# A change to a kernel

A Trainium2 kernel in raw Bass. Each change is traced through the code before it is run; then its result is given, and at the end why.

## The inputs

From the reference program:

~~~python
kernel_name = 'mk_flamingo_gated_d1_seqx_r4_e9f7d0'
~~~

The reference program's inputs, by name, type and shape:

~~~text
x: float32 [4, 512, 256]
ctx_1024: float32 [4, 512, 256]
mask_Bx1xSxS2_ik1: int32 [4, 1, 512, 512]
g_xattn: float32 [1]
g_ffn: float32 [1]
L0_xattn_adj: float32 [512, 512]
L0_xattn_Wq: float32 [256, 256]
L0_xattn_bq: float32 [256]
L0_xattn_Wk: float32 [256, 256]
L0_xattn_bk: float32 [256]
L0_xattn_Wv: float32 [256, 256]
L0_xattn_bv: float32 [256]
L0_xattn_Wo: float32 [256, 256]
L0_xattn_bo: float32 [256]
L0_ffn_gate_w: float32 [8, 256]
L0_ffn_w1: float32 [8, 256, 1024]
L0_ffn_b1: float32 [8, 1024]
L0_ffn_w2: float32 [8, 1024, 256]
L0_ffn_b2: float32 [8, 256]
~~~

## The kernel

This version passes the check below. Parts that the changes do not touch are left out, as marked.

~~~python
from contextlib import ExitStack
import concourse.bass as bass
from concourse import mybir
ALU = mybir.AluOpType
ACT = mybir.ActivationFunctionType
AX = mybir.AxisListType
F32 = mybir.dt.float32
BF16 = mybir.dt.bfloat16
I32 = mybir.dt.int32
ds = bass.ds
P = 128
EPS = 1e-5
SHUT = 1e28
BIG = 3e38
K_PARTS = (3, 3, 2)
PAIRS = sum(K_PARTS)
def build(nc, x, ctx_in, mask, g_xattn, g_ffn, adj, Wq, bq, Wk, bk, Wv, bv, Wo, bo,
          gate_w, w1, b1, w2, b2, out):
    B, S, E = x.shape
    X, _, DFF = w1.shape
    D = P // PAIRS
    H = E // D
    QT = S // P
    EC = E // P
    FC = DFF // P
    TOK = B * S
    NT = TOK // P
    SLOTS = NT + X - 1
    SLOTS_R = SLOTS + SLOTS % 2
    KNOWN = TOK - TOK // B
# ... lines 31 to 37 left out
    NG = H // HG
    QH = 2
    GROUPS = QH * NG
    QPG = QT // QH
    TPG = QPG * HG
    TILES = GROUPS * TPG
# ... lines 44 to 48 left out
    NS = 3
    NTB = 2
    LT = 4
# ... lines 52 to 55 left out
    FIRST_ACT = (5, PAIRS, 0, 0)
# ... lines 57 to 68 left out
    PRO = ["Wq", "Wk", "small", "next x", "next x", "next ctx", "next ctx", "next q", "next k", "next q", "next k",
           "Wv", "Wo", "gate"]
    PRE = len(PRO)
    FIRST_NEXT = PRO.index("next x")
# ... lines 73 to 75 left out
    USES = sorted([(10, "values", 0), (11, "values", 1)] + TAIL_A
                  + [(12, "next x", 0), (14, "next x", 1), (17, "next ctx", 0), (19, "next ctx", 1),
                     (21, "next q", 0), (26, "next k", 0), (30, "next q", 1), (35, "next k", 1)]
                  + [(45, "heads", 2), (46, "heads", 3), (50, "turn", 2), (52, "turn", 3), (53, "out", 2),
                     (56, "out", 3), (61, "normed", 2), (63, "gate", (2,)), (64, "normed", 3),
                     (66, "gate", (3,))], key=lambda use: use[0])
    LAST_USES = sorted([(10, "values", 0), (11, "values", 1), (13, "heads", 0), (14, "heads", 1), (16, "turn", 0),
                        (18, "turn", 1), (20, "out", 0), (22, "out", 1), (27, "normed", 0), (29, "normed", 1),
                        (31, "gate", (0, 1)), (39, "rank", 0), (45, "heads", 2), (46, "heads", 3), (48, "turn", 2),
                        (50, "turn", 3), (52, "out", 2), (54, "out", 3), (59, "normed", 2), (61, "gate", (2,)),
                        (62, "normed", 3), (64, "gate", (3,))], key=lambda use: use[0])
    NEXT_USES = [(k, w, a) for k, w, a in USES if w.startswith("next")]
    ACT_AT, VE_AT, ACT_QK_AT, VE_QK_AT = 1, 1, 2, 3
    OUT_STATS_AT = VE_AT + 1
    OUT_RSTD = ({32: 0, 36: 1, 56: 2, 59: 3}, {23: 0, 25: 1, 55: 2, 57: 3})
    ROW_STEPS = ({36: 0, 39: 1, 59: 2, 63: 3}, {25: 0, 27: 1, 57: 2, 59: 3})
    SHIFT_STEP, EXP_STEP, PICK_STEPS = (45, 33), (46, 34), ((47, 48, 49), (35, 36, 37))
    STATS_STEPS, RSTD_STEP, NORM_STEPS = (61, 62, 64, 65), 66, (67, 69, 71, 73)
    CAST_STEPS = {n + VE_QK_AT + 1: (i, w, a) for i, (n, w, a) in enumerate(USES)
                  if w in ("next q", "next k")}
# ... lines 96 to 102 stand in the diff
    WV_STEP, WO_STEP, GATE_STEP, FIRST_NORM_STEPS = 2, 4, 6, (2, 3, 4, 5)
    assert min(USES)[0] >= LAG and max(USES)[0] + 3 < LAG + TILES
    PER = len(USES)
    LAST_SHIFT = len(LAST_USES) - PER
    assert PER % 2 == 0 and len(NEXT_USES) == NEXT
    def at_step(uses, n):
        return [(i, w, a) for i, (k, w, a) in enumerate(uses) if k == n]
    def ready(b, i):
        return b * PER + (PRE + i + 1)
    def free(b, i):
        return b * (PER // 2) + (PRE + i) // 2
    def first_next(j):
        return FIRST_NEXT + j - PRE
    def setup_at(what):
        return PRO.index(what) - PRE
    with ExitStack() as st:
        def sb(name, shape, dt=F32):
            return st.enter_context(nc.sbuf_tensor(name, shape, dt))
        def sem(name):
            return st.enter_context(nc.semaphore(name))
# ... lines 123 to 145 left out
        ident = sb("ident", [P, P])
# ... lines 147 to 168 left out
        zrow = atT[0:1, 0].rearrange("p c q -> p (c q)")
# ... lines 170 to 189 left out
        empty = sb("empty", [P, TOK * X // P, 2], I32)
# ... lines 191 to 199 left out
        ones = sb("ones", [P, P], BF16)
# ... lines 201 to 215 left out
        bank = [st.enter_context(nc.psum_tensor(f"bank{i}", [P, 512], F32)) for i in range(8)]
        sc_bank, tr_bank, pv_bank, sp_bank = bank[0:NS], bank[NS:NS + NTB], bank[5], bank[6:8]
        x1_d = nc.dram_tensor("x1_d", [TOK + 1, E], F32, kind="Internal").ap()
        xn_d = nc.dram_tensor("xn_d", [TOK + 1, E], F32, kind="Internal").ap()
        slot_d = nc.dram_tensor("slot_d", [X * TOK + P, 2], I32, kind="Internal").ap()
        x_v = x.rearrange("b (t p) e -> b p t e", p=P)
        c_v = ctx_in.rearrange("b (t p) e -> b p t e", p=P)
        m_v = mask.rearrange("b o (t p) s -> b p (o t) s", p=P)
        adj_v = adj.rearrange("(t p) s -> p t s", p=P)
        xt_v = x.rearrange("b (t p) e -> (b t) p e", p=P)
        out_v = out.rearrange("b s e -> (b s) e")
        w1_v = w1.rearrange("x (k p) f -> x p k f", p=P)
        (s_small, s_gatew, s_bcast, s_x, s_ctx, s_mask, s_const, s_m, s_stat, s_mv, s_rstd,
         s_xn, s_p0, s_rest, s_p1, s_parts, s_stack, s_adjm, s_penal, s_v, s_score,
         s_xT, s_masked, s_shact, s_shpool, s_trans, s_cact, s_abs, s_pv, s_osb, s_tg, s_vinit) = [
            sem(n) for n in (
                "small", "gatew", "bcast", "x", "ctx", "mask", "const", "m", "stat", "mv",
                "rstd", "xn", "p0", "rest", "p1", "parts", "stack", "adjm", "penal", "v",
                "score", "xT", "masked", "shact", "shpool", "trans", "cact", "abs", "pv", "osb", "tg", "vinit")]
# ... lines 235 to 241 stand in the diff
        s_md = [sem("md0"), sem("md1")]
        (t_rinv, t_attn, t_atT, t_x1, t_stat, t_mv, t_rstd, t_row, t_x2T, t_rowfree, r_dve, t_ones) = [
            sem("t_" + n) for n in (
                "rinv", "attn", "atT", "x1", "stat", "mv", "rstd", "row", "x2T", "rowfree", "r_dve", "ones")]
        (r_exp, r_sub, r_oh, r_pair, r_scat, r_free, r_ids, r_init, r_eid, r_w2,
         r_b2, r_mx, r_st, r_wt) = [sem("r_" + n) for n in (
             "exp", "sub", "oh", "pair", "scat", "free", "ids", "init", "eid",
             "w2", "b2", "mx", "st", "wt")]
        r_slots = [sem("r_slots0"), sem("r_slots1")]
        (f_xt, f_xgT, f_h, f_hT, f_y, f_tmp, f_out, f_gi, f_xi, f_si) = [
            sem("f_" + n) for n in ("xt", "xgT", "h", "hT", "y", "tmp", "out", "gi", "xi", "si")]
        e_dve, e_eid, e_slots, e_idx = (sem("e_" + n) for n in ("dve", "eid", "slots", "idx"))
        e_w1 = [sem(f"e_w1{u}") for u in range(len(ew1))]
        e_row, e_x1 = ([sem(f"e_{n}{u}") for u in range(EROWS)] for n in ("row", "x1"))
        e_sc = [sem(f"e_sc{u}") for u in range(EOUT)]
        f_w1 = [sem("f_w1_0"), sem("f_w1_1")]
        f_row = [sem("f_row0"), sem("f_row1")]
        f_x1 = [sem("f_x1_0"), sem("f_x1_1")]
        f_sc = [sem("f_sc0"), sem("f_sc1")]
        def xg_bank(u):
            return bank[0][:, u * E:(u + 1) * E]
        def h_bank(u, c):
            return bank[1 + 2 * u + c // 4][:, (c % 4) * P:(c % 4 + 1) * P]
        def y_bank(u):
# ... lines 266 to 272 stand in the diff
        FIRST = 16 * 2 * PAIRS
        STACKED = NQ * FIRST
        def place_of(h):
            m, near = divmod(h, H // EC)
            return near * EC + m
        def stack_in(eng, par, t, g, m0, m1, ranks, done):
            pairs = [(q, k) for q, n in enumerate(K_PARTS) for k in range(n)]
            for rank in ranks:
                a = pairs[rank][t]
                eng.dma_start(
                    stack[rank:P:PAIRS, par, t, g * HG * EC:(g + 1) * HG * EC].rearrange(
                        "p o (h m) s -> p (o h) m s", m=EC)[:, :, m0:m1].rearrange("p h m s -> p h (m s)"),
                    parts[g * (P // NQ):(g + 1) * (P // NQ), t, a, m0:m1].rearrange("p m s -> p (m s)")).then_inc(done, 16)
        def tile_of(n):
            g, r = divmod(n % TILES, TPG)
            qh, hg = divmod(g, NG)
            q2, j = divmod(r, HG)
            return g, qh * QPG + q2, q2, hg * HG + j, j
        @block.sync
        def _(sp):
# ... lines 293 to 300 left out
            sp.dma_start(rowsq[0:EC], bq.rearrange("(c p) -> c p", p=P)).then_inc(s_small, 16)
            sp.dma_start(rowsq[EC:2 * EC], bk.rearrange("(c p) -> c p", p=P)).then_inc(s_small, 16)
            sp.dma_start(maski[:], m_v[0]).then_inc(s_mask, 16)
            sp.dma_start(adjr[:], adj_v).then_inc(s_adj, 16)
            load_w(2)
            load_w(3)
            sp.dma_start(gate_r, gate_w).then_inc(s_gatew, 16)
            for dst, src in ((bvb[:], bv), (bob[:], bo)):
                sp.dma_start(dst, src.rearrange("(o e) -> o e", o=1).to_broadcast([P, E])).then_inc(s_bcast, 16)
            for n, g in enumerate((g_xattn, g_ffn)):
                sp.dma_start(gr[:, n:n + 1], g.rearrange("(o e) -> o e", o=1).to_broadcast([P, 1])).then_inc(s_bcast, 16)
            sp.wait_ge(s_xT, 2)
            sp.dma_start(xin[:], x_v[1]).then_inc(s_x, 16)
            sp.wait_ge(s_xT, 4)
            sp.dma_start(cin[:], c_v[1]).then_inc(s_ctx, 16)
            for m in range(EC):
                for g in range(NQ):
                    for t in range(2):
# ... lines 319 to 324 stand in the diff
                u = k % 2
                sp.wait_ge(t_row, b * 4 + k + 1)
                sp.dma_start(x1_d[ds((t + u) * P, P), :], rows[:, u, 0:E]).then_inc(t_out[u], 16)
                sp.dma_start(xn_d[ds((t + u) * P, P), :], rows[:, u, E:2 * E]).then_inc(t_out[u], 16)
            def next_xres(b, nxt, k):
                sp.wait_ge(t_x1, b * 4 + k + 1)
                if nxt is not None:
                    load_xres(nxt + k % 2, k % 2)
            def rows_free(b, k):
                for u in range(2):
                    sp.wait_ge(t_out[u], b * 64 + (16 * k + 32))
                    sp.wait_ge(t_x2T, b * 4 + k + u + 1)
                    sp.sem_inc(t_rowfree, 1)
            def tail_pair(b, t, k, nxt):
                for u in range(2):
                    next_xres(b, nxt, k + u)
                for u in range(2):
                    rows_out(b, t, k + u)
# ... lines 343 to 351 left out
            for b in range(B - 1):
# ... lines 353 to 363 left out
                for side in range(2):
                    sp.wait_ge(s_parts, (b + 1) * 4 + 3 + side)
                    for g in range(NQ):
                        stack_in(sp, par, side, g, 0, EC, range(PAIRS), s_stack)
# ... lines 368 to 376 left out
            sp.dma_start(b2b, b2.rearrange("(o x) e -> o (x e)", o=1).to_broadcast([P, X * E]).rearrange(
# ... lines 378 to 385 left out
            for s in range(EARLY):
                at = sp.value_load(base_i[0:1, s:s + 1], min_val=0, max_val=X * TOK)
# ... lines 388 to 397 left out
            sp.wait_ge(s_pv, B * GROUPS)
# ... lines 399 to 405 left out
            def load_slots(j, v, after=None):
                at = sp.value_load(base_i[0:1, ds(j + EARLY, 1)], min_val=0, max_val=X * TOK)
# ... lines 408 to 430 left out
        @block.gpsimd
        def _(po):
            po.memset(ident[:], 0.0).then_inc(s_const, 1)
            po.memset(ones[:], 1.0).then_inc(s_const, 1)
# ... lines 435 to 437 left out
            po.affine_select(out=ident[:], in_=ident[:], compare_op=ALU.not_equal, fill=1.0, base=0,
# ... lines 439 to 449 left out
            po.affine_select(out=ltri[:], in_=ones[:], compare_op=ALU.is_gt, fill=0.0, base=0,
# ... lines 451 to 461 left out
                n += 2
            numbers(seven[:], X, -1, X)
            numbers(region[:], X, TOK, 0)
            numbers(region0[:], X, TOK, 0)
            numbers(thr[:], NT, P, 0)
            numbers(slotn[:], SLOTS_R, 1, 0)
            po.memset(live[:, 0:1], 0.0).then_inc(s_const, 1)
            po.memset(live[:, 1:], 1.0).then_inc(s_const, 1)
            po.memset(dead[:, 0:1], 1e6).then_inc(s_const, 1)
            po.memset(dead[:, 1:], 0.0).then_inc(s_const, 1)
            po.memset(o_sb[:, :, 1, :], 1.0).then_inc(t_ones, 1)
            po.memset(logit[:], 0.0).then_inc(t_ones, 1)
            po.memset(empty[:, :, 0], TOK).then_inc(r_init, 1)
            po.memset(empty[:, :, 1], 0).then_inc(r_init, 1)
            po.memset(zrow, 0.0).then_inc(r_init, 1)
            po.wait_ge(r_init, 3)
            po.dma_start(slot_d[0:X * TOK].rearrange("(p s) a -> p s a", p=P), empty[:]).then_inc(r_fill, 16)
# ... lines 479 to 484 stand in the diff
                                 ).then_inc(s_adjm, 1)
            def cast(b, i, t, m):
                wait_apart(po, s_md[i % 2], free(b, i) + 1)
                po.tensor_copy(parts[:, t, 1, m], rest[:]).then_inc(s_p1, 1)
            def split(t, m, nxt):
                po.wait_ge(s_p1, nxt * 4 + (2 * m + t + 1))
                po.tensor_tensor(parts[:, t, 2, m], rest[:], parts[:, t, 1, m], ALU.subtract).then_inc(s_parts, 1)
            po.wait_ge(s_adj, 16)
            for qt in range(QT // 2):
                mask(0, qt)
            norm(1)
            def tail_rstd(b, k):
                u = k % 2
                wait_apart(po, t_mv, b * 4 + k + 1)
                po.tensor_scalar(mv2[:, u, 1:2], mv2[:, u, 1:2], EPS, None, ALU.add).then_inc(t_eps, 1)
                po.wait_ge(t_eps, b * 4 + k + 1)
                po.tensor_tensor(rstd2[:, u:u + 1], mv2[:, u, 1:2], minus_half[:, 0:1],
# ... lines 502 to 507 left out
            def to_slots(t):
                po.indirect_dma_start(slot_d, bass.IndirectOffsetOnAxis(ap=posi[:, t:t + 1], axis=0),
                                      pair[:, t], None, bounds_check=X * TOK - 1,
                                      oob_is_err=False).then_inc(r_scat, 16)
            def slots_written(b):
                po.wait_ge(r_scat, b * (16 * QT) + 16 * QT)
                po.sem_inc(r_free, 1)
# ... lines 515 to 518 left out
            def early_normed(s):
                if s >= EROWS:
                    wait_apart(po, f_xt, s - EROWS + 1)
                po.indirect_dma_start(erow[s % EROWS][1], None, xn_d,
                                      bass.IndirectOffsetOnAxis(ap=eidx[:, s:s + 1], axis=0)
                                      ).then_inc(e_row[s % EROWS], 16)
# ... lines 525 to 530 left out
            def early_scatter(s):
                wait_apart(po, f_out, s + 1)
                po.indirect_dma_start(out_v, bass.IndirectOffsetOnAxis(ap=eidx[:, s:s + 1], axis=0),
                                      eout[:, s % EOUT], None, bounds_check=TOK - 1,
                                      oob_is_err=False).then_inc(e_sc[s % EOUT], 16)
            def step(b, n, last=False):
                if (n < TILES or not last) and n % 8 not in ACT_SHIFTS:
                    m = n % TILES % NB
                    wait_apart(po, s_masked, b * TILES + n + 1)
                    po.tensor_scalar(prob[:, m], prob[:, m], -1.0, negmax[:, m:m + 1], ALU.mult, ALU.add
                                     ).then_inc(s_shpool, 1)
                if n in OUT_RSTD[last]:
                    tail_rstd(b, OUT_RSTD[last][n])
                if n == SLOT_STEPS[last][0]:
                    pairs(b)
                if n in SLOT_STEPS[last]:
                    to_slots(SLOT_STEPS[last].index(n))
                if n == SCATTERED_STEP[last]:
                    slots_written(b)
                if n in LATE_MASK_STEPS:
                    if b > 0 and LATE_MASK_STEPS[n] == QT // 2:
                        wait_apart(po, s_masked, b * TILES)
                    mask(b, LATE_MASK_STEPS[n])
# ... lines 554 to 559 stand in the diff
                if n in CAST_STEPS:
                    i, what, m = CAST_STEPS[n]
                    cast(b, i, int(what == "next k"), m)
                if n in SPLIT_STEPS:
                    i, what, m = SPLIT_STEPS[n]
                    split(int(what == "next k"), m, b + 1)
                if n in MASK_STEPS:
# ... lines 567 to 573 stand in the diff
                for n in range(LAG, LAG + TILES):
# ... lines 575 to 582 stand in the diff
            early_x(2)
            for k in range(2):
                tail_rstd(B, k)
            for s in range(EROWS, EARLY):
                early_normed(s)
            early_x(EROWS)
            pairs(B)
            for t in range(QT):
                to_slots(t)
            early_scatter(0)
            early_scatter(1)
            early_x(EROWS + 1)
            early_scatter(2)
            def gather_normed(j, i, v):
                wait_apart(po, r_slots[v], i * 16 + 16)
                po.tensor_copy(gidx[:, v:v + 1], slots[:, ds(j + EARLY, 1), 0]).then_inc(f_gi, 1)
                wait_apart(po, f_gi, j + 1)
                po.indirect_dma_start(rows[:, v, E:2 * E], None, xn_d,
# ... lines 601 to 610 left out
            def scatter(j, v):
                wait_apart(po, f_si, j + 1)
                po.indirect_dma_start(out_v, bass.IndirectOffsetOnAxis(ap=sidx[:, v:v + 1], axis=0),
                                      orow[:, v], None, bounds_check=TOK - 1,
                                      oob_is_err=False).then_inc(f_sc[v], 16)
            def scattered(i, v):
                po.wait_ge(f_sc[v], i * 16 + 16)
                po.sem_inc(f_free, 1)
# ... lines 619 to 638 left out
                hand_on(i * 2 + 2, i, 0, i + 2)
            hand_on(LATE - 3, (LATE - 4) // 2, 1, LATE // 2 - 1)
            for j in range(LATE - 2, LATE):
                hand_on(j, (j - 1) // 2, j % 2, None, more=False)
        @block.tensor
        def _(pe):
            def bank_free(b, i):
                k = PRE + i
                if b > 0 or k >= 2:
                    pe.wait_ge(s_md[k % 2], free(b, i))
                return sp_bank[k % 2]
            pe.wait_ge(s_const, 3)
            def turn_w(w, i):
                pe.wait_ge(s_wraw[w], 16)
                o = bank_free(0, i)
                for k in range(EC):
                    for m in range(EC):
# ... lines 656 to 664 stand in the diff
            turn_w(1, setup_at("Wk"))
            pe.wait_ge(s_small, 48)
            pe.wait_ge(s_perm, 1)
            nr, nq = X * FC, 2 * EC
            o = bank_free(0, setup_at("small"))
            pe.transpose(o[:, 0:nr], rowsm, ident[0:nr, 0:nr])
            pe.transpose(o[:, nr:nr + nq], rowsp.rearrange("c g d h -> c (g d h)"), ident[0:nq, 0:nq]).then_inc(s_m, 1)
            def turn_in(b, i, src, k):
                o = bank_free(b, i)
                for t in range(QT):
                    mm = pe.transpose(o[:, t * P:(t + 1) * P], src[:, t, k * P:(k + 1) * P], ident[:])
                mm.then_inc(s_m, 1)
            def project(b, i, w, src, m, k):
                o = bank_free(b, i) if k == 0 else sp_bank[i % 2]
                mm = pe.matmul(o[:], wT[:, w, k, m * P:(m + 1) * P], src[:, k],
                               start=k == 0, stop=k == EC - 1)
                if k == EC - 1:
                    mm.then_inc(s_m, 1)
            def next_use(b, i, what, k, nxt):
                if what == "next x":
# ... lines 685 to 687 left out
                if what == "next ctx":
# ... lines 689 to 691 left out
                if what == "next q":
# ... lines 693 to 695 left out
                if what == "next k":
# ... lines 697 to 699 left out
            def next_rest(b, i, what, k):
                if what == "next q":
                    project(b, i, 0, xT, k, 1)
                if what == "next k":
# ... lines 704 to 711 left out
            def tail_use(b, i, what, k):
                if what == "rank":
                    pe.wait_ge(r_oh, b + 1)
                    o = bank_free(b, i)
                    for t in range(QT):
                        pe.matmul(o[:, QT * X:(QT + 1) * X], ones[:], onehot[:, t], start=t == 0,
# ... lines 718 to 720 left out
                    for t in range(QT - 1):
                        for t2 in range(t + 1, QT):
                            mm = pe.matmul(o[:, t2 * X:(t2 + 1) * X], ones[:], onehot[:, t], start=False,
# ... lines 724 to 736 left out
                if what == "heads":
                    o = bank_free(b, i)
                    for a in range(NG):
                        mm = pe.transpose(o[:, a * P:(a + 1) * P], o_sb[:, a, int(k < 2), u * P:(u + 1) * P],
                                          ident[:])
                if what == "turn":
                    pe.wait_ge(t_attn, b * 4 + k + 1)
                    o = bank_free(b, i)
                    for c in range(EC):
                        mm = pe.transpose(o[:, c * P:(c + 1) * P], attn[:, u, c * P:(c + 1) * P], ident[:])
# ... lines 747 to 751 left out
                if what == "normed":
                    pe.wait_ge(t_row, b * 4 + k + 1)
                    o = bank_free(b, i)
                    for c in range(EC):
                        mm = pe.transpose(o[:, c * P:(c + 1) * P], rows[:, u, E + c * P:E + (c + 1) * P],
                                          ident[:])
# ... lines 758 to 766 left out
            def transposes(b, n):
# ... lines 768 to 773 left out
                for c in range(QT):
                    mm = pe.transpose(tr_bank[n % NTB][:, c * P:(c + 1) * P], prob[:, n % TILES % NB, c * P:(c + 1) * P],
                                      ident[:])
                mm.then_inc(s_trans, 1)
            def weigh(b, g, c):
                if c == 0:
                    pe.wait_ge(s_cact, b * TILES + TPG * (g + 1))
                    pe.wait_ge(s_osb, b * GROUPS + (g + 2))
                hg = g % NG
                for j in range(HG):
                    mm = pe.matmul(pv_bank[32 * j:32 * j + 32, (g % 2) * HALF:(g % 2 + 1) * HALF],
                                   vals[:, c, hg * HG + j, :], pt[:, g % 2, c, j, :],
                                   start=c == 0, stop=c == QT - 1)
                if c == QT - 1:
                    mm.then_inc(s_pv, 1)
            def step(b, n, uses, last=False):
                if n < TILES or not last:
                    if n < NG * TPG and n % TPG == 0 and b == 0:
                        pe.wait_ge(s_first[n // TPG], FIRST)
# ... lines 793 to 795 left out
                if LT <= n and (n < TILES + LT or not last):
                    transposes(b, n - LT)
                if n >= LP + TPG and (n - LP) % TPG in (0, 2):
                    g, c = divmod(n - LP - TPG, TPG)
                    if g == 0 and c == 0:
                        pe.wait_ge(s_v, b * 2 + 2)
                    weigh(b, g, c)
                    weigh(b, g, c + 1)
                for i, what, k in at_step(uses, n - 1):
                    if what.startswith("next"):
                        next_rest(b, i, what, k)
                for i, what, k in at_step(uses, n):
                    if what == "heads" and k == 2:
                        pe.wait_ge(s_osb, b * GROUPS + (NG + 2))
                    if what == "values":
                        values(b, i, k)
                    elif what.startswith("next"):
                        next_use(b, i, what, k, b + 1)
                    else:
                        tail_use(b, i, what, k)
            keep_busy(8)
            for j, (n, what, k) in enumerate(NEXT_USES):
                next_use(0, first_next(j), what, k, 0)
# ... lines 819 to 827 stand in the diff
                    turn_w(3, setup_at("Wo"))
                if n == GATE_STEP:
                    pe.wait_ge(s_gatew, 16)
                    o = bank_free(0, setup_at("gate"))
                    for k in range(EC):
                        mm = pe.transpose(o[:, k * X:(k + 1) * X], gate_r[:, k * P:(k + 1) * P], ident[0:X, 0:X])
                    mm.then_inc(s_m, 1)
            for b in range(B - 1):
                for n in range(LAG, LAG + TILES):
                    step(b, n, USES)
            def early_turn(s):
                pe.wait_ge(e_row[s % EROWS], 16 * (s // EROWS + 1))
                for k in range(EC):
                    mm = pe.transpose(xg_bank(s % 2)[:, k * P:(k + 1) * P],
                                      erow[s % EROWS][1][:, k * P:(k + 1) * P], ident[:])
                mm.then_inc(f_xt, 1)
            def early_hidden(s, half):
                u = s % 2
                w = s % len(ew1)
                if half == 0:
                    pe.wait_ge(e_w1[w], 16 * (s // len(ew1) + 1))
                    pe.wait_ge(f_xgT, s + 1)
                for c in range(half * FC // 2, (half + 1) * FC // 2):
                    for k in range(EC):
                        mm = pe.matmul(h_bank(u, c), ew1[w][:, k, c * P:(c + 1) * P], xgT[:, u, k],
                                       start=k == 0, stop=k == EC - 1)
                    mm.then_inc(f_h, 1)
            def early_y(s, half):
                u = s % 2
                e = pe.value_load(eid[0:1, s:s + 1], min_val=0, max_val=X - 1)
                if half == 0:
                    pe.wait_ge(f_tmp, s + (2 if s in (1, 2) else 1))
                    pe.wait_ge(r_w2, 16 * X)
                for c in range(half * FC // 2, (half + 1) * FC // 2):
                    pe.wait_ge(f_hT, s * FC + c + 1)
                    w = w2s[:, ds(e, 1), c, :].rearrange("p x e -> p (x e)")
                    mm = pe.matmul(early_y_bank(s), hT[:, u, c], w, start=c == 0, stop=c == FC - 1)
                if half == 1:
                    mm.then_inc(f_y, 1)
            def last_tail(what, k=0):
                i = next(i for i, (n, w, a) in enumerate(TAIL_A) if w == what and (what == "gate" or a == k))
# ... lines 869 to 879 stand in the diff
            last_tail("heads", 1)
            early_hidden(0, 1)
            early_turn(1)
            last_tail("turn", 0)
            last_tail("turn", 1)
            early_hidden(1, 0)
            last_tail("out", 0)
            last_tail("out", 1)
            early_hidden(1, 1)
            early_y(0, 0)
            early_y(0, 1)
            early_turn(2)
            last_tail("normed", 0)
            last_tail("normed", 1)
            early_hidden(2, 0)
            last_tail("gate")
            early_hidden(2, 1)
# ... lines 897 to 899 left out
            for s in range(2, EARLY):
                if s + 1 < EARLY:
                    early_turn(s + 1)
                for half in range(2):
                    early_y(s, half)
                if s + 1 < EARLY:
                    for half in range(2):
                        early_hidden(s + 1, half)
            def turn_rows(i, v):
                pe.wait_ge(f_row[v], i * 16 + 16)
                for k in range(EC):
                    mm = pe.transpose(xg_bank((v + EARLY) % 2)[:, k * P:(k + 1) * P], rows[:, v, E + k * P:E + (k + 1) * P],
                                      ident[:])
# ... lines 913 to 940 left out
        @block.scalar
        def _(act):
# ... lines 943 to 953 left out
            act.activation(rowsp.rearrange("c g d h -> c g h d"), rowsq.rearrange("c (g h d) -> c g h d", h=HG, d=D),
                           ACT.Copy).then_inc(s_perm, 1)
# ... lines 956 to 962 left out
            def next_use(b, i, what, k, nxt):
                o = sp_bank[i % 2]
                act.wait_ge(s_m, ready(b, i))
                if what in ("next x", "next ctx"):
                    dst = xT if what == "next x" else cT
                    act.activation(dst[:, k], o[:], ACT.Copy).then_inc(s_xT, 1)
                    act.wait_ge(s_xT, nxt * 4 + (1 if what == "next x" else 3) + k)
                    act.sem_inc(s_md[i % 2], 1)
                else:
                    t = int(what == "next k")
                    if nxt == 1:
                        for g in range(NG):
                            act.wait_ge(s_first[g], FIRST)
# ... lines 976 to 979 left out
            def tail_use(b, i, what, k):
# ... lines 981 to 987 left out
                act.sem_inc(s_md[i % 2], 1)
# ... lines 989 to 999 left out
            def step(b, n, uses, last=False):
                c = n - LE
                if 0 <= c and (c < TILES or not last):
                    g, qt, q2, h, j = tile_of(c)
                    act.wait_ge(s_trans, b * TILES + c + 1)
                    if c >= 2 * TPG:
                        act.wait_ge(s_pv, b * GROUPS + (c // TPG - 1))
# ... lines 1007 to 1009 left out
                if n >= LO + TPG and (n - LO) % TPG == 0:
                    g = (n - LO) // TPG - 1
                    act.wait_ge(s_pv, b * GROUPS + g + 1)
                    act.activation(o_sb[:, g % NG, g // NG], pv_bank[:, (g % 2) * HALF:(g % 2 + 1) * HALF],
# ... lines 1014 to 1018 left out
                for i, what, k in at_step(uses, n - ACT_AT):
                    if what in ("next x", "next ctx"):
                        next_use(b, i, what, k, b + 1)
                    elif not what.startswith("next"):
                        tail_use(b, i, what, k)
                for i, what, k in at_step(uses, n - ACT_QK_AT):
                    if what in ("next q", "next k"):
# ... lines 1026 to 1034 left out
            for j, (n, what, k) in enumerate(NEXT_USES):
                next_use(0, first_next(j), what, k, 0)
                if (what, k) == ("next ctx", 1):
                    take_abs(0, 0)
                    shut_out(0, 0)
                if (what, k) == ("next k", 0):
                    take_abs(0, 1)
                    shut_out(0, 1)
                if (what, k) == ("next q", 1):
                    act.wait_ge(s_parts, 2)
                    stack_in(act, ds(0, 1), 1, 0, 0, 1, range(FIRST_ACT[0]), s_first[0])
            stack_in(act, ds(0, 1), 1, 1, 0, 1, range(FIRST_ACT[1]), s_first[1])
# ... lines 1047 to 1060 left out
                    act.wait_ge(s_bcast, 64)
                    act.activation(tg[:], gr[:], ACT.Tanh).then_inc(s_tg, 1)
            for b in range(B - 1):
                for n in range(LAG, LAG + TILES):
                    step(b, n, USES)
            def turned_rows(s, u):
                act.wait_ge(f_xt, s + 1)
                act.activation(xgT[:, u], xg_bank(u).rearrange("p (k q) -> p k q", k=EC),
                               ACT.Copy).then_inc(f_xgT, 1)
            def hidden(s, u, e, half):
                act.wait_ge(f_h, s * FC + (half + 1) * (FC // 2))
                for c in range(half * FC // 2, (half + 1) * FC // 2):
                    act.activation(hT[:, u, c], h_bank(u, c), ACT.Relu, bias=b1c[:, ds(e * FC + c, 1)]
                                   ).then_inc(f_hT, 1)
            def expert_of(s):
                return act.value_load(eid[0:1, ds(s, 1)], min_val=0, max_val=X - 1)
            def last_tail(what, k):
                i = next(i for i, (n, w, a) in enumerate(TAIL_A) if w == what and a == k)
# ... lines 1079 to 1088 stand in the diff
            hidden(0, 0, e, 1)
            turned_rows(1, 1)
            last_tail("turn", 0)
            last_tail("turn", 1)
            e = expert_of(1)
            hidden(1, 1, e, 0)
            hidden(1, 1, e, 1)
            turned_rows(2, 0)
            last_tail("normed", 0)
            last_tail("normed", 1)
            e = expert_of(2)
            hidden(2, 0, e, 0)
            route_exp(B)
            hidden(2, 0, e, 1)
            turned_rows(3, 1)
            for s in range(3, EARLY):
                e = expert_of(s)
                for half in range(2):
                    hidden(s, s % 2, e, half)
                if s + 1 < EARLY:
                    turned_rows(s + 1, (s + 1) % 2)
            def expert(j, v, last=False):
                u = (v + EARLY) % 2
                e = act.value_load(eid[0:1, ds(j + EARLY, 1)], min_val=0, max_val=X - 1)
                for half in range(2):
                    hidden(j + EARLY, u, e, half)
                if not last:
                    turned_rows(j + (EARLY + 1), 1 - u)
            act.wait_ge(r_eid, 1)
            turned_rows(EARLY, EARLY % 2)
# ... lines 1119 to 1123 left out
        @block.vector
        def _(ve):
            def norm_stats(b, t):
                ve.wait_ge(s_x, b * 16 + 16)
                ve.bn_stats(stats[:, t], xin[:, t]).then_inc(s_stat, 1)
                wait_apart(ve, s_stat, b * QT + t + 1)
                ve.bn_aggr(mv[:, t], stats[:, t]).then_inc(s_mv, 1)
# ... lines 1131 to 1134 left out
            def next_use(b, i, what, m, nxt):
                if what not in ("next q", "next k"):
                    return
                t = int(what == "next k")
# ... lines 1139 to 1145 left out
            def values(b, i, h):
# ... lines 1147 to 1154 left out
                ve.sem_inc(s_md[i % 2], 1)
            def tail_use(b, i, what, k):
                o = sp_bank[i % 2]
                if what == "heads":
# ... lines 1159 to 1163 left out
                    ve.tensor_tensor(attn[:, u].rearrange("p (h d) -> p h d", d=D), o4[:, :, 0:D],
                                     rinv[:, u].rearrange("p (h o) -> p h o", o=1).to_broadcast([P, H, D]),
                                     ALU.mult).then_inc(t_attn, 1)
                    ve.wait_ge(t_attn, b * 4 + k + 1)
                    ve.sem_inc(s_md[i % 2], 1)
# ... lines 1169 to 1198 left out
            def per_tile(ap):
                return ap.rearrange("p (t o) -> p t o", o=1).to_broadcast([P, QT, X])
            def per_expert(ap):
                return ap.rearrange("p (o x) -> p o x", o=1).to_broadcast([P, QT, X])
# ... lines 1203 to 1245 left out
            def per_slot(ap):
                return ap.rearrange("p (s o) -> p s o", o=1).to_broadcast([P, EARLY, X])
            def per_slot_expert(ap):
                return ap.rearrange("p (o x) -> p o x", o=1).to_broadcast([P, EARLY, X])
            def early_count():
                early(ve.tensor_tensor(cnt[:], region[:], region0[:], ALU.subtract))
                early(ve.tensor_tensor(cmp_t[:, :, 1:NT], cnt[:].rearrange("p (x o) -> p x o", o=1).to_broadcast([P, X, NT - 1]),
                                       thr[:, 1:NT].rearrange("p (o t) -> p o t", o=1).to_broadcast([P, X, NT - 1]),
                                       ALU.is_ge))
            def early_tiles():
                early(ve.tensor_reduce(tiles[:], cmp_t[:, :, 1:NT], AX.X, ALU.add))
                early(ve.tensor_scalar(span[:], tiles[:], -float(P), float(TOK), ALU.mult, ALU.add))
# ... lines 1258 to 1266 left out
            def early_base():
# ... lines 1268 to 1270 left out
                ve.tensor_scalar(base_i[:, 0:EARLY], bf[:, 0:EARLY], float(X * TOK), None, ALU.min).then_inc(e_eid, 1)
# ... lines 1272 to 1280 left out
            def early_span():
                early(ve.tensor_scalar(stepd[:], stepd[:], float(P), float(TOK), ALU.mult, ALU.add))
            gate_i = next(i for i, (n, w, k) in enumerate(USES) if w == "gate")
            last_gate_i = next(i for i, (n, w, k) in enumerate(LAST_USES) if w == "gate")
            def step(b, n, uses, last=False):
# ... lines 1286 to 1296 left out
                for i, what, k in at_step(uses, n - VE_AT):
                    if what == "values":
                        values(b, i, k)
                    elif not what.startswith("next"):
# ... lines 1301 to 1341 left out
                if not last and b + 2 < B:
                    if n in STATS_STEPS:
                        norm_stats(b + 2, STATS_STEPS.index(n))
                    if n in NORM_STEPS:
                        norm(b + 2, NORM_STEPS.index(n))
            for t in range(QT):
                norm_stats(0, t)
            for t in range(QT):
                norm(0, t)
            small = setup_at("small")
            ve.wait_ge(s_md[small % 2], free(0, small) + 1)
            for j, (n, what, m) in enumerate(NEXT_USES):
                i = first_next(j)
                next_use(0, i, what, m, 0)
                if what in ("next q", "next k"):
                    t = int(what == "next k")
                    ve.wait_ge(s_md[i % 2], free(0, i) + 1)
                    ve.tensor_copy(parts[:, t, 1, m], rest[:]).then_inc(s_p1, 1)
# ... lines 1360 to 1367 stand in the diff
                    norm(1, FIRST_NORM_STEPS.index(n))
            ve.wait_ge(s_tg, 2)
            ve.wait_ge(s_bcast, 64)
# ... lines 1371 to 1377 stand in the diff
            for b in range(B - 1):
                for n in range(LAG, LAG + TILES):
                    step(b, n, USES)
            for n in range(LAG, LO + TILES + 1):
                step(B - 1, n, LAST_USES, True)
            ve.sem_inc(f_free, 2)
            ve.sem_inc(f_tmp, 2)
            def expert_out(s, e, y, x, o, w):
                ve.tensor_tensor(o, y, b2b[:, ds(e, 1), :].rearrange("p x e -> p (x e)"), ALU.add).then_inc(f_tmp, 1)
                ve.wait_ge(f_tmp, s + 3)
                ve.scalar_tensor_tensor(out=o, in0=o, scalar=w, in1=x, op0=ALU.mult, op1=ALU.add).then_inc(f_out, 1)
            def early_out(s):
                e = ve.value_load(eid[0:1, s:s + 1], min_val=0, max_val=X - 1)
                ve.wait_ge(f_y, s + 1)
                ve.wait_ge(e_x1[s % EROWS], 16 * (s // EROWS + 1))
                if s >= EOUT:
                    ve.wait_ge(e_sc[s % EOUT], 16 * (s // EOUT))
                expert_out(s, e, early_y_bank(s), erow[s % EROWS][0], eout[:, s % EOUT],
                           slots[:, s].bitcast(F32)[:, 1:2])
            def last_tail(what, k=0):
                i = next(i for i, (n, w, a) in enumerate(TAIL_A) if w == what and (what == "gate" or a == k))
# ... lines 1399 to 1424 left out
            then(ve.tensor_tensor(cmp_t[:], cnt[:].rearrange("p (x o) -> p x o", o=1).to_broadcast([P, X, NT]),
                                  thr[:].rearrange("p (o t) -> p o t", o=1).to_broadcast([P, X, NT]), ALU.is_gt))
# ... lines 1427 to 1437 left out
            then(ve.tensor_tensor(cmp_l, slot_l.rearrange("p (s o) -> p s o", o=1).to_broadcast([P, LATE_R, X]),
                                  src[:].rearrange("p (o x) -> p o x", o=1).to_broadcast([P, LATE_R, X]), ALU.is_ge))
            then(ve.tensor_reduce(ef_l, cmp_l, AX.X, ALU.add))
            then(ve.tensor_scalar(eid[:, EARLY:], ef_l, float(X - 1), None, ALU.min))
            then(ve.tensor_tensor(cmp_l, cmp_l,
                                  span[:].rearrange("p (o x) -> p o x", o=1).to_broadcast([P, LATE_R, X]), ALU.mult))
            then(ve.tensor_reduce(bf_l, cmp_l, AX.X, ALU.add))
            then(ve.scalar_tensor_tensor(out=bf_l, in0=slot_l, scalar=float(P), in1=bf_l, op0=ALU.mult, op1=ALU.add))
            ve.tensor_scalar(base_i[:, EARLY:], bf_l, least[:, 0:1], float(X * TOK), ALU.add, ALU.min).then_inc(r_eid, 1)
# ... lines 1447 to 1483 left out
~~~

## The check

Each version is built for the chip and then run in the instruction-level simulator with its race detector on. The run must end, and the outputs must be finite and agree with the reference within bounds. A version can fail by a data race, a semaphore race, a deadlock, NaN or inf, wrong values, a read of memory that it has not written, or a refusal by the build. The simulator fills memory that was never written with NaN and refuses most reads of bytes that still belong to an earlier tile.

## Change 1, to the kernel above

~~~diff
--- before.py
+++ after.py
@@ -96,7 +96,7 @@
     SPLIT_STEPS = {n + 1: use for n, use in CAST_STEPS.items()}
     SLOT_STEPS, SCATTERED_STEP = ((53, 55, 57, 59), (41, 43, 45, 47)), (72, 60)
     TABLE_STEPS = (41, 42, 43, 44, 45, 48, 49, 50, 51, 52, 57, 58)
-    INDEX_STEP = TILES - 2
+    INDEX_STEP, NORMED_STEPS = TILES - 5, (TILES - 5, TILES - 2)
     ABS_STEPS = {29: 0, 34: 1, 40: 2, 45: 3}
     SHUT_STEPS = {31: 0, 36: 1, 44: 2, 48: 3}
     MASK_STEPS, LATE_MASK_STEPS = {42: 0, 44: 1}, {13: 2, 15: 3}
@@ -235,7 +235,7 @@
         s_wraw = [sem(f"wraw{w}") for w in range(4)]
         s_waited = [sem("waited0"), sem("waited1")]
         t_x, t_out = ([sem(f"{n}{k}") for k in range(2)] for n in ("t_xres", "t_out"))
-        s_adj, s_perm = sem("adj"), sem("perm")
+        s_adj, s_perm, s_issued = sem("adj"), sem("perm"), sem("issued")
         s_first = [sem(f"first{g}") for g in range(NG)]
         r_fill, f_free = sem("r_fill"), sem("f_free")
         s_eps, t_eps, s_half = sem("eps"), sem("t_eps"), sem("half")
@@ -266,7 +266,7 @@
             return bank[5 + u][:, 0:E]
         def early_y_bank(s):
             return y_bank(0 if s == 1 else s % 2)
-        block = st.enter_context(nc.Block())
+        block = st.enter_context(nc.Block(no_gpsimd_drain=True))
         def wait_apart(eng, s, value):
             eng.wait_ge(s, value)
             eng.sem_inc(s_waited[eng is nc.vector], 1)
@@ -319,6 +319,8 @@
                         sp.wait_ge(s_parts, 2 * m + t + 1)
                         stack_in(sp, ds(0, 1), t, g, m, m + 1, range(FIRST_ACT[m * NQ + g] if t == 1 else 0, PAIRS),
                                  s_first[m * NQ + g])
+                    if (m, g) == (0, 0):
+                        sp.sem_inc(s_issued, 1)
             def load_xres(t, u):
                 sp.dma_start(xres[:, u], xt_v[ds(t, 1)].rearrange("b p e -> p (b e)")).then_inc(t_x[u], 16)
             def rows_out(b, t, k):
@@ -479,6 +481,9 @@
             po.dma_start(slot_d[X * TOK:], empty[:, 0]).then_inc(r_fill, 16)
             for d in (x1_d, xn_d):
                 po.dma_start(d[TOK:TOK + 1, :], zrow).then_inc(r_fill, 16)
+            half = QT // 2 * P
+            po.dma_start(xn_d[TOK - 2 * half:TOK - half].rearrange("(o r) e -> o r e", o=1),
+                         zrow.rearrange("o (r e) -> o r e", r=1).to_broadcast([1, half, E])).then_inc(r_fill, 16)
             def mask(b, qt):
                 wait_apart(po, s_penal, b * QT + qt + 1)
                 po.tensor_tensor(adjm[:, qt], adjr[:, qt], maski[:, qt].bitcast(F32), ALU.subtract
@@ -554,6 +559,8 @@
                 if last:
                     if n == INDEX_STEP:
                         early_index()
+                    if n in NORMED_STEPS:
+                        early_normed(NORMED_STEPS.index(n))
                     return
                 if n == RSTD_STEP and b + 2 < B:
                     norm(b + 2)
@@ -567,7 +574,7 @@
                     if MASK_STEPS[n] == 0:
                         wait_apart(po, s_masked, b * TILES + TILES // 2)
                     mask(b + 1, MASK_STEPS[n])
-            po.wait_ge(r_fill, 64)
+            po.wait_ge(r_fill, 80)
             for n in range(LAG):
                 step(0, n)
             for b in range(B - 1):
@@ -575,8 +582,6 @@
                     step(b, n)
             for n in range(LAG, LAG + TILES):
                 step(B - 1, n, True)
-            early_normed(0)
-            early_normed(1)
             early_x(0)
             early_normed(2)
             early_x(1)
@@ -656,9 +661,9 @@
                         mm = pe.transpose(o[:, k * E + m * P:k * E + (m + 1) * P],
                                           wraw[:, w, m, k * P:(k + 1) * P], ident[:])
                 mm.then_inc(s_m, 1)
-            def keep_busy(n):
+            def keep_busy(n, o=bank[0]):
                 for _ in range(n):
-                    pe.matmul(bank[0][:, 0:2 * P], ones[:], ident[:].bitcast(BF16), start=True, stop=True)
+                    pe.matmul(o[:, 0:2 * P], ones[:], ident[:].bitcast(BF16), start=True, stop=True)
             keep_busy(15)
             turn_w(0, setup_at("Wq"))
             keep_busy(16)
@@ -819,9 +824,13 @@
                 next_rest(0, first_next(j), what, k)
             pe.wait_ge(s_parts, 2)
             keep_busy(46)
+            pe.wait_ge(s_issued, 1)
+            keep_busy(12)
             pe.wait_ge(t_ones, 2)
             for n in range(LAG):
                 step(0, n, USES)
+                if n < LT:
+                    keep_busy(5, pv_bank)
                 if n == WV_STEP:
                     turn_w(2, setup_at("Wv"))
                 if n == WO_STEP:
@@ -869,11 +878,11 @@
                 tail_use(B, i + LAST_SHIFT, what, TAIL_A[i][2])
             for n in range(LAG, TILES + LT):
                 step(B - 1, n, LAST_USES, True)
-            for c in range(QT):
-                weigh(B - 1, GROUPS - 1, c)
             pe.wait_ge(s_masked, B * TILES)
             pe.wait_ge(e_eid, 1)
             early_turn(0)
+            for c in range(QT):
+                weigh(B - 1, GROUPS - 1, c)
             early_hidden(0, 0)
             pe.wait_ge(s_osb, B * GROUPS + 2)
             last_tail("heads", 0)
@@ -1079,10 +1088,10 @@
                 tail_use(B, i + LAST_SHIFT, what, k)
             for n in range(LAG, TILES + LE):
                 step(B - 1, n, LAST_USES, True)
+            turned_rows(0, 0)
             act.wait_ge(s_pv, B * GROUPS)
             act.activation(o_sb[:, (GROUPS - 1) % NG, (GROUPS - 1) // NG],
                            pv_bank[:, (GROUPS - 1) % 2 * HALF:((GROUPS - 1) % 2 + 1) * HALF], ACT.Copy).then_inc(s_osb, 1)
-            turned_rows(0, 0)
             act.wait_ge(e_eid, 1)
             e = expert_of(0)
             hidden(0, 0, e, 0)
@@ -1360,8 +1369,9 @@
                     ve.wait_ge(s_p1, 2 * m + t + 1)
                     ve.tensor_tensor(parts[:, t, 2, m], rest[:], parts[:, t, 1, m], ALU.subtract
                                      ).then_inc(s_parts, 1)
-            for t in range(QT):
-                norm_stats(1, t)
+                if (what, m) == ("next q", 1):
+                    for t in range(QT):
+                        norm_stats(1, t)
             for n in range(LAG):
                 step(0, n, USES)
                 if n in FIRST_NORM_STEPS:
@@ -1371,7 +1381,7 @@
             ve.wait_ge(s_vinit, 2)
             ve.wait_ge(s_const, 19)
             ve.wait_ge(t_ones, 2)
-            ve.wait_ge(r_fill, 64)
+            ve.wait_ge(r_fill, 80)
             ve.sem_inc(t_rowfree, 2)
             ve.sem_inc(r_free, 1)
             ve.sem_inc(s_osb, 2)
~~~

### Trace

1. Hunks in order.
 - `INDEX_STEP` moves from TILES-2 to TILES-5, and `NORMED_STEPS` is new.
 - Semaphore `s_issued` is added.
 - `nc.Block` gains `no_gpsimd_drain=True`.
 - sync increments `s_issued` after (m, g) = (0, 0).
 - gpsimd adds a fifth `r_fill` DMA: zeros from `zrow` into a block of `xn_d`.
 - gpsimd's last block issues `early_normed(0)` and `(1)` inside its steps. The later calls go, and its `r_fill` wait becomes 80.
 - `keep_busy` takes a bank.
 - tensor waits `s_issued`, runs 12 fillers, then 5 per step into `pv_bank` for n < LT.
 - tensor runs `early_turn(0)` before the last `weigh` group.
 - scalar runs `turned_rows(0, 0)` before the last `pv_bank` copy.
 - vector runs `norm_stats(1, t)` inside the loop, after "next q" 1.
 - vector's `r_fill` wait becomes 80.

2. Shapes. K_PARTS gives PAIRS = 8, so D = 16. The masks cover query tiles 0 to 3, so QT = 4. `FIRST_ACT` has four entries, NG = 4, and `32 * j` in `weigh` gives HG = 4. Then H = 16, E = 256, EC = 2, GROUPS = 8, TPG = 2*4 = 8 and TILES = 64. `INDEX_STEP` is 59 and the gathers are at 59 and 62. The last loop runs n from LAG to LAG+63, with LAG at most 10, so each is met exactly once.

3. Fill DMA. half = 2*128 = 256. The destination is rows TOK-512 to TOK-257, the first half of the last batch, as [1, 256, 256]. `zrow` is [1, 256], viewed [1, 1, 256] and broadcast to [1, 256, 256], so the shapes match. The Trainium skill allows a repeated source in a DMA, and each destination element is named once. The source was memset before `po.wait_ge(r_init, 3)`.

4. Does any reader of `r_fill` now see a count that several increments can meet? There are five DMAs of 16, which is 80. Both printed waits ask for 80, the full total. No other wait on it is printed.

5. Can the fill overwrite real rows, or `zrow` change under it? `zrow` lies in `atT`. Vector passes `ve.wait_ge(r_fill, 80)` before `ve.sem_inc(t_rowfree, 2)` and `s_osb`. The `atT` contents descend from `t_attn`, a vector increment made after that wait. `rows_out` waits `t_row`, also vector. So both the overwrite of `atT` and the later writes of these rows follow the fill.

6. `s_issued`. Sync waits `s_parts` 1 and 2, issues its share of both stacks, and increments once. Tensor has already passed `pe.wait_ge(s_parts, 2)`. Sync's earlier waits, `s_xT` 2 and 4, come from scalar's "next x" and "next ctx" uses, whose tensor parts are already issued. The single increment is enough for wait 1, and no cycle forms.

7. Fillers. `ident` as bf16 is [128, 256], finite bits. `keep_busy(12)` writes bank 0 before step 0 needs it. The fillers into bank 5 run at n = 0..3. The first `weigh` needs n >= LP+TPG, at least 8, and opens with start=True for c = 0. Scalar reads bank 5 only after `s_pv` of the current group. Tensor writes stay in program order, so no engine shares bank 5 with a filler. The outputs are 256 fp32 columns, inside one bank.

8. `norm_stats(1)`. NEXT_USES order is x0, x1, ctx0, ctx1, q0, k0, q1, k1. It waits `s_x` 32, and sync issues that load after `s_xT` 2, long met by q1. The order s_stat, s_mv within vector is unchanged: four tiles of batch 0, then four of batch 1. Only the k1 use now follows instead of leading. `norm(1)` on gpsimd comes after and waits as before.

9. Gather data. Do steps 59 and 62 read rows that sync is still writing? Rows k = 2, 3 of the last block are made at vector steps 57 and 59, so their writes can overlap the gather. They belong to the last batch's first half. Early tiles are counted with `ALU.is_ge` on full tiles, after rank at 39 of the last block, and KNOWN is TOK - TOK//B. So `eidx` should name batches up to B-2, or row TOK. In the passing version `early_normed(2)` was already unordered against the second-half rows of the last tail, since `early_turn(2)` comes after "out" 1. The range is judged by the rows named. The new fill keeps the remaining block written.

10. Are the batch B-2 rows complete? Their last pair comes from k = 0, 1 of the last block, row steps 25 and 27. The order to gpsimd runs through sync, its slot loads and `early_index`, whose lines are left out. `early_normed` has no wait on `eidx` itself, so the printed lines leave that wait to `early_index`.

11. Deadlock from blocking gpsimd at 59 rather than 62? Within a step the shift and `OUT_RSTD` come first, and rstd 2 and 3 were done at 55 and 57. Vector's table ends at 58 and its row at 59. Tensor transposes tile n-4, so vector reaches those without shift 60. Besides the shifts of tiles 60 and 61, one item now sits behind the block: `slots_written` at step 60, which increments `r_free`. If sync's early slot loads waited on `r_free`, a cycle would form. The scatters themselves are at 41..47 and increment `r_scat` directly. The waiter on `r_free` is left out; vector's seed `ve.sem_inc(r_free, 1)` marks it as the token for reusing `pair`, used by the next routing. No cycle is visible.

12. Tensor tail. `early_turn(0)` waits `s_masked` B*64, `e_eid`, and `e_row[0]` 16, which comes from gpsimd step 59. None of these needs the last `weigh`. Sync's `s_pv` wait stands after the early slot loads. It writes bank 0, last used by score tile 63 (63 % 3 = 0), which the `s_masked` wait covers. Then `weigh` waits `s_cact`, done in scalar's loop before `turned_rows(0, 0)`, and `s_osb` B*8+1, which needs group 6's copy, also in that loop. Scalar then waits `f_xt` 1, which tensor gives before `weigh`. There is no cycle.

13. Memory reuse. `xgT` is now written before the last `weigh` reads `pt` and `vals`, and `erow[0][1]` and `erow[1][1]` are written about five tiles sooner. Their allocation lines are left out, so an alias cannot be seen or excluded. `early_x(0)` and `early_normed(2)` stay behind the loop.

14. Block flag. The final scatters have completion semaphores `f_sc` and `e_sc`; the closing waits are left out. The Trainium skill names the completion semaphore as what shows landed data.

15. Weighing. No printed line gives a fault. The riskiest new access is the gather at 59 beside the row writes of the last batch; the full-tile count over known tokens closes it. The hidden aliases of `erow` and `xgT`, and the waiter on `r_free`, leave room for a race or a hang. The forecast is a pass.

Verdict before the run: it passes the check (chance of passing: 72 in 100).

### Result

The version passed the check. It also gave the right result on a Trainium2 chip.

## Why change 1 passed

A near version failed with a semaphore race:

~~~text
SemaphoreRace: PE (I-2089) waits for semaphore $144 first0 >= 192, which can be met by SP (I-73) (incremented it to 16), SP (I-74) (incremented it to 32), SP (I-75) (incremented it to 48), SP (I-76) (incremented it to 64), Activation (I-6391) (incremented it to 80), SP (I-77) (incremented it to 96), Activation (I-6392) (incremented it to 112), SP (I-78) (incremented it to 128), Activation (I-6393) (incremented it to 144), SP (I-79) (incremented it to 160), Activation (I-6394) (incremented it to 176), SP (I-80) (incremented it to 192) and also by SP (I-76) (incremented it to 64), Activation (I-6391) (incremented it to 80), SP (I-77) (incremented it to 96), Activation (I-6392) (incremented it  [cut]
~~~

From that version to this one:

~~~diff
--- before.py
+++ after.py
@@ -236,5 +236,5 @@
         s_waited = [sem("waited0"), sem("waited1")]
         t_x, t_out = ([sem(f"{n}{k}") for k in range(2)] for n in ("t_xres", "t_out"))
-        s_adj, s_perm = sem("adj"), sem("perm")
+        s_adj, s_perm, s_issued = sem("adj"), sem("perm"), sem("issued")
         s_first = [sem(f"first{g}") for g in range(NG)]
         r_fill, f_free = sem("r_fill"), sem("f_free")
@@ -320,4 +320,6 @@
                         stack_in(sp, ds(0, 1), t, g, m, m + 1, range(FIRST_ACT[m * NQ + g] if t == 1 else 0, PAIRS),
                                  s_first[m * NQ + g])
+                    if (m, g) == (0, 0):
+                        sp.sem_inc(s_issued, 1)
             def load_xres(t, u):
                 sp.dma_start(xres[:, u], xt_v[ds(t, 1)].rearrange("b p e -> p (b e)")).then_inc(t_x[u], 16)
@@ -480,4 +482,7 @@
             for d in (x1_d, xn_d):
                 po.dma_start(d[TOK:TOK + 1, :], zrow).then_inc(r_fill, 16)
+            half = QT // 2 * P
+            po.dma_start(xn_d[TOK - 2 * half:TOK - half].rearrange("(o r) e -> o r e", o=1),
+                         zrow.rearrange("o (r e) -> o r e", r=1).to_broadcast([1, half, E])).then_inc(r_fill, 16)
             def mask(b, qt):
                 wait_apart(po, s_penal, b * QT + qt + 1)
@@ -570,5 +575,5 @@
                         wait_apart(po, s_masked, b * TILES + TILES // 2)
                     mask(b + 1, MASK_STEPS[n])
-            po.wait_ge(r_fill, 64)
+            po.wait_ge(r_fill, 80)
             for n in range(LAG):
                 step(0, n)
@@ -820,7 +825,6 @@
             pe.wait_ge(s_parts, 2)
             keep_busy(46)
-            for landed in range(2 * PAIRS - 4, 2 * PAIRS):
-                pe.wait_ge(s_first[0], 16 * landed)
-                keep_busy(3)
+            pe.wait_ge(s_issued, 1)
+            keep_busy(12)
             pe.wait_ge(t_ones, 2)
             for n in range(LAG):
@@ -1378,5 +1382,5 @@
             ve.wait_ge(s_const, 19)
             ve.wait_ge(t_ones, 2)
-            ve.wait_ge(r_fill, 64)
+            ve.wait_ge(r_fill, 80)
             ve.sem_inc(t_rowfree, 2)
             ve.sem_inc(r_free, 1)
~~~

The place most easily broken is the pause in tensor's filler run. The near version paced it with `pe.wait_ge(s_first[0], 16 * landed)` for landed 12 to 15, so 192, 208, 224 and 240, below `FIRST` = 256. `s_first[0]` collects 16 stack DMAs of 16 each: 11 issued by SP and, by `FIRST_ACT[0]` = 5, 5 by Activation. They may complete in any order, so different sets of 12 can bring it to 192. The message shows one set, SP (I-73) to (I-80) with Activation (I-6391) to (I-6394), and another that starts at SP (I-76).

This version waits on `s_issued` for 1. Its only printed increment is sync's `sp.sem_inc(s_issued, 1)` at (m, g) = (0, 0), so only one increment can meet the wait. It proves issue, not landing, which is enough: `keep_busy(12)` reads `ones` and `ident`, and the data is still guarded by `pe.wait_ge(s_first[n // TPG], FIRST)`, the full count. The deciding rule comes from the message: a wait must not be reachable by different increments, unless each one it does not count is ordered after the wait or after the increments it counts. The Trainium skill's DMA page agrees that a partial count does not tell which bytes landed. Harm on a chip from the near version: not run.

The new fill follows the same rule, with both printed `r_fill` waits at the full 80.

The trace in hindsight. The forecast was right. Step 6 decided it, with one increment for one wait, and step 4 did the same for `r_fill`: 5 × 16 = 80. Step 6 did not say why full `s_first[0]` counts are safe and partial ones are not. Step 13 is wrong on one figure: `NORMED_STEPS` is (59, 62) and gpsimd's last shift is for tile 63, so the gather into `erow[0][1]` moves about five tiles sooner but the one into `erow[1][1]` only about two. Step 10 left the order of the gather after `eidx` to hidden lines, step 11 the waiter on `r_free`, step 13 the placement of `erow` and `xgT`; step 12's bank for score tile 63 assumes an unprinted index, and step 9 guesses at which rows are named. The pass shows that none of these failed in the simulated run; the chip's right result is separate evidence for its own run.

To carry over. When a change paces an engine by a semaphore that several DMAs increment, check that each wait asks for the full total, or that every increment it does not count is ordered after the wait or after the increments it counts; for a mere pacing point, check for a semaphore with a single ordered increment and that the data keeps its own full-count wait.
